# A change to a kernel

A Trainium2 kernel in raw Bass. Each change is traced through the code before it is run; then its result is given, and at the end why.

## The inputs

The reference program's inputs, by name, type and shape:

~~~text
x: float32 [16, 64, 256]
ctx_768: float32 [16, 1024, 192]
L0_xattn_Wq: float32 [256, 256]
L0_xattn_bq: float32 [256]
L0_xattn_Wk: float32 [256, 192]
L0_xattn_bk: float32 [256]
L0_xattn_Wv: float32 [256, 192]
L0_xattn_bv: float32 [256]
L0_attn_w_qkv: float32 [256, 768]
L0_attn_ln_w: float32 [256]
L0_attn_w_proj: float32 [256, 256]
L0_ffn_gate_w: float32 [8, 256]
L0_ffn_w1: float32 [8, 256, 704]
L0_ffn_w2: float32 [8, 704, 256]
L0_ffn_w3: float32 [8, 256, 704]
L0_ffn_sw1: float32 [256, 384]
L0_ffn_sw2: float32 [384, 256]
L0_ffn_sw3: float32 [256, 384]
L1_xattn_Wq: float32 [256, 256]
L1_xattn_bq: float32 [256]
L1_xattn_Wkv: float32 [512, 192]
L1_xattn_bkv: float32 [512]
L1_xattn_Wo: float32 [256, 256]
L1_xattn_bo: float32 [256]
L1_attn_attention_mask: int32 [4, 512]
L1_attn_ln_attn_g: float32 [256]
L1_attn_ln_attn_b: float32 [256]
L1_attn_Wq: float32 [256, 256]
L1_attn_bq: float32 [256]
L1_attn_Wk: float32 [256, 256]
L1_attn_bk: float32 [256]
L1_attn_Wv: float32 [256, 256]
L1_attn_bv: float32 [256]
L1_attn_ln_conv_g: float32 [256]
L1_attn_ln_conv_b: float32 [256]
L1_attn_conv_w: float32 [256, 64, 4]
L1_attn_conv_b: float32 [256]
L1_attn_ln_boom_g: float32 [256]
L1_attn_ln_boom_b: float32 [256]
L1_attn_Wb: float32 [1024, 256]
L1_attn_bb: float32 [1024]
L1_attn_Wu: float32 [256, 1024]
L1_attn_bu: float32 [256]
L1_ffn_router_W: float32 [256, 8]
L1_ffn_router_b: float32 [8]
L1_ffn_W1: float32 [8, 256, 1024]
L1_ffn_b1: float32 [8, 1024]
L1_ffn_W2: float32 [8, 1024, 256]
L1_ffn_b2: float32 [8, 256]
L2_xattn_Wq: float32 [256, 512]
L2_xattn_Wk: float32 [192, 512]
L2_xattn_Wv: float32 [192, 512]
L2_xattn_Wo: float32 [512, 256]
L2_xattn_bo: float32 [256]
L2_attn_theta_log: float32 [128]
L2_attn_nu_log: float32 [128]
L2_attn_gamma_log: float32 [128]
L2_attn_B_re: float32 [128, 256]
L2_attn_B_im: float32 [128, 256]
L2_attn_C_re: float32 [256, 128]
L2_attn_C_im: float32 [256, 128]
L2_attn_D: float32 [256]
L2_ffn_Wg: float32 [256, 8]
L2_ffn_bg: float32 [8]
L2_ffn_W1: float32 [8, 256, 1024]
L2_ffn_W2: float32 [8, 256, 1024]
L2_ffn_W3: float32 [8, 1024, 256]
L3_xattn_Wq: float32 [256, 512]
L3_xattn_Wk: float32 [192, 512]
L3_xattn_Wv: float32 [192, 512]
L3_xattn_Wo: float32 [512, 256]
L3_xattn_bo: float32 [256]
L3_attn_in_proj_w: float32 [256, 1024]
L3_attn_conv_w: float32 [512, 1, 3]
L3_attn_conv_b: float32 [512]
L3_attn_x_proj_w: float32 [512, 544]
L3_attn_dt_proj_w: float32 [512, 512]
L3_attn_dt_proj_b: float32 [512]
L3_attn_out_proj_w: float32 [512, 256]
L3_attn_A_log: float32 [512, 16]
L3_attn_D_param: float32 [512]
L3_ffn_k0: bool [512, 1024]
L3_ffn_k1: bool [1024, 1024]
L3_ffn_k2: bool [1024, 256]
L3_ffn_s0: float32 []
L3_ffn_s1: float32 []
L3_ffn_s2: float32 []
~~~

## The kernel

This version passes the check below. Parts that the changes do not touch are left out, as marked.

~~~python
import concourse.bass as bass
from concourse import mybir
from contextlib import ExitStack
F32 = mybir.dt.float32
F32R = mybir.dt.float32r
U8 = mybir.dt.uint8
I32 = mybir.dt.int32
ALU = mybir.AluOpType
ACT = mybir.ActivationFunctionType
AX = mybir.AxisListType
P = 128
B, S, D = 16, 64, 256
# ... lines 13 to 15 left out
SK, CC = 1024, 192
C1 = CC - P
KT = SK // P
HALF = 512
# ... lines 20 to 23 left out
class Chip:
    SEMS = 36
    def __init__(self, nc):
# ... lines 27 to 43 left out
        self.last_expert = [nc.alloc_semaphore(f"last_expert_{n}") for n in ("rows_out", "rows_spread", "marked", "made", "added")]
# ... lines 45 to 107 left out
    def tile(self, dve, j):
        n = self.n
        if self.ahead and j == NT - 1:
            return
        dve.bn_stats(self.raw[:, j, :], self.src[:, j, :]).then_inc(self.measured, 1)
        dve.wait_ge(self.measured, 2 * j + 1)
        dve.bn_aggr(n.mv[:, j, :], self.raw[:, j, :]).then_inc(self.measured, 1)
# ... lines 115 to 292 left out
class FirstKeys:
    UNITS = 6
    def __init__(self, chip, sb, w):
        self.ct0, self.ct1 = sb(P, SK), sb(P, SK)
        self.Wk0, self.Wv0, self.Wkv1, self.bk = sb(P, D), sb(P, D), sb(P, D), sb(P, DC)
        self.kT, self.v = sb(P, DC, SK), sb(P, KT, D)
        q = "L1_xattn_"
        self.loads = [(self.ct0[:, :], w["ctxT"][0, 0:P])] + [(self.ct1[g * C1:g * C1 + C1, :], w["ctxT"][0, P:CC]) for g in range(2)] + [
            (self.Wk0[:, :], w[q + "Wk"][0:P]), (self.Wkv1[0:C1, :], w[q + "Wk"][P:CC]),
            (self.Wv0[:, :], w[q + "Wv"][0:P]), (self.Wkv1[C1:P, :], w[q + "Wv"][P:CC]), (self.bk[:, :], w[q + "bk"])]
        self.filled, self.ready = chip.first_kv_filled, chip.first_kv_ready
    def products(self, pe, banks, units):
        for n in units:
            j, values, keys = n // 2, banks[n], banks[n + 1]
            pe.matmul(keys, self.Wkv1[0:C1, tile(j // 2)], self.ct1[0:C1, halves(j % 2)], start=True, stop=False)
            for t in range(2):
                pe.matmul(values[:, t * D:(t + 1) * D], self.ct1[C1:P, tile(2 * j + t)], self.Wkv1[C1:P, :],
                          start=(t == 0), stop=False)
            for t in range(2):
                ins = pe.matmul(values[:, t * D:(t + 1) * D], self.ct0[:, tile(2 * j + t)], self.Wv0[:, :],
                                start=False, stop=(t == 1))
            ins.then_inc(self.filled, 1)
            pe.matmul(keys, self.Wk0[:, tile(j // 2)], self.ct0[:, halves(j % 2)], start=False, stop=True
# ... lines 316 to 346 left out
class Features:
    def __init__(self, first, both, dve_copied, act_copied):
        self.first, self.both, self.dve_copied, self.act_copied = first, both, dve_copied, act_copied
    def wait(self, eng, h):
# ... lines 351 to 353 left out
        elif h and self.both:
            eng.wait_ge(self.dve_copied, 1)
            eng.wait_ge(self.act_copied, 1)
        elif h:
            eng.wait_ge(self.act_copied, DC)
def normed_jobs(chip, src, keep, dst, ident, jobs, loads=(), gain=None, twice=False, sets=(), setup=None, early=None,
# ... lines 360 to 368 left out
        by_scalar, by_vector, both, nbanks = LATE_BY_SCALAR, LATE_BY_VECTOR, True, nbanks + DC
    elif first:
        by_scalar, by_vector = (), tuple(range(first, NT))
    with Stage(chip) as st:
# ... lines 373 to 382 left out
        def turn_tiles(pe, tiles):
            for j in tiles:
                if j in by_scalar:
                    pe.wait_ge(act_normed, by_scalar.index(j) + 1)
                elif j in by_vector:
# ... lines 388 to 437 left out
        def _(dve):
# ... lines 439 to 442 left out
            elif first:
# ... lines 444 to 483 left out
        def _(act):
# ... lines 485 to 518 left out
            elif statistics:
# ... lines 520 to 649 left out
def halves(h):
    return slice(h * HALF, (h + 1) * HALF)
# ... lines 652 to 712 left out
def lru(chip, X, xn, xnT, ident, w, front, ahead):
# ... lines 714 to 716 left out
    with ExitStack() as es:
# ... lines 718 to 728 left out
        def recurrence(st, turned, banks, features, act_steps, statistics, next_norm):
            driven, steps, scanned, turned_early, parts_in, read_out, added = st.sems(7)
# ... lines 731 to 736 left out
            def on_pe(pe):
# ... lines 738 to 775 left out
                pe.wait_ge(added, 5)
            def on_dve(dve):
# ... lines 778 to 806 left out
                for j in range(NT):
                    dve.wait_ge(read_out, j + 1)
                    dve.tensor_tensor(X[:, j, :], X[:, j, :], out[j][:, 0:D], ALU.add).then_inc(added, 1)
                    dve.wait_ge(added, j + 1)
# ... lines 811 to 827 left out
def front_views(chip, *shapes):
    views, at = [], 0
    for shape in shapes:
# ... lines 831 to 836 left out
        elif len(shape) == 3:
# ... lines 838 to 846 left out
def tile(j):
    return slice(j * P, (j + 1) * P)
# ... lines 849 to 985 left out
def conv_pool_mlp(chip, X, xn, xnT, ident, w, front, ahead):
# ... lines 987 to 990 left out
    with ExitStack() as es:
# ... lines 992 to 1037 left out
        def pooled(st, turned, banks, features, act_steps, statistics, next_norm):
# ... lines 1039 to 1042 left out
            projected, evicted, queries_pooled, keyed, keys_pooled, valued, added = st.sems(7)
# ... lines 1044 to 1080 left out
            def on_dve(dve):
# ... lines 1082 to 1099 left out
                def by_values(j):
# ... lines 1101 to 1103 left out
                    if j >= 2:
                        dve.wait_ge(added, j - 1)
# ... lines 1106 to 1108 left out
                    dve.tensor_tensor(H[:, j, :], H[:, j, :], t_sb[j % 2][:, :], ALU.add).then_inc(added, 1)
                    dve.wait_ge(added, j + 1)
# ... lines 1111 to 1172 left out
        self.both = self.all_by_expert[:, :, :].rearrange("p e j -> p j e")
# ... lines 1174 to 1241 left out
def routed_experts(chip, X, xn, xnT, ident, logits, K, tables, width, gated, loads_of, ahead, shared=None, step=None, first_kv=None):
# ... lines 1243 to 1248 left out
    RING = 4
    with ExitStack() as es:
# ... lines 1251 to 1283 left out
        with Stage(chip) as st:
# ... lines 1285 to 1303 left out
            steps, ranked, numbered, placed, tabled, shifted, exp_done = st.sems(7)
# ... lines 1305 to 1308 left out
            (padded, turned, taken_ready, up_filled, silu_done, hid_ready, down_filled, given_ready,
             rest_filled, rest_done, first_added, added, earlier_written, all_written) = st.sems(14)
# ... lines 1311 to 1406 left out
            def _(pe):
# ... lines 1408 to 1490 left out
                else:
                    pe.wait_ge(added, 2)
# ... lines 1493 to 1495 left out
            def _(act):
# ... lines 1497 to 1508 left out
                choice.exponent(act).then_inc(exp_done, 1)
# ... lines 1510 to 1554 left out
            def _(dve):
# ... lines 1556 to 1591 left out
                dve.wait_ge(exp_done, 1)
# ... lines 1593 to 1619 left out
                def measure(j):
                    dve.wait_ge(*landed(j))
                    dve.scalar_tensor_tensor(out=X[:, j, :], in0=back[:, j, :], scalar=scale[:, 0, j:j + 1],
                                             in1=X[:, j, :], op0=ALU.mult, op1=ALU.add).then_inc(added, 1)
                    dve.wait_ge(added, j + 1)
# ... lines 1625 to 1683 left out
def capacity_experts(chip, X, xn, xnT, ident, w, front, ahead):
# ... lines 1685 to 1691 left out
    RING = 4
    with ExitStack() as es:
# ... lines 1694 to 1734 left out
        with Stage(chip) as st:
# ... lines 1736 to 1751 left out
            (turned, taken_ready, up_filled, silu_done, hid_ready, down_filled, out_ready, turned_back, given_ready,
             added, steps, ranked, numbered, placed, found, shifted, exp_done) = st.sems(17)
# ... lines 1754 to 1900 left out
            def _(act):
# ... lines 1902 to 1912 left out
                choice.exponent(act).then_inc(exp_done, 1)
# ... lines 1914 to 1931 left out
            def _(dve):
# ... lines 1933 to 1938 left out
                def add_early(j):
                    dve.wait_ge(chip.slots_gathered_early[j // 4], 64)
                    dve.scalar_tensor_tensor(out=X[:, j, :], in0=back_early[:, j, :], scalar=scale[:, 1, j:j + 1],
                                             in1=X[:, j, :], op0=ALU.mult, op1=ALU.add).then_inc(added, 1)
# ... lines 1943 to 1946 left out
                def add_gathered(j):
                    dve.wait_ge(*landed(j))
                    dve.wait_ge(added, j + 1)
                    dve.scalar_tensor_tensor(out=X[:, j, :], in0=back[:, j, :], scalar=kept_scale[:, j:j + 1],
                                             in1=X[:, j, :], op0=ALU.mult, op1=ALU.add).then_inc(added, 1)
                def measure(j):
                    dve.wait_ge(added, NT + j + 1)
# ... lines 1954 to 1981 left out
                dve.wait_ge(exp_done, 1)
# ... lines 1983 to 2008 left out
def one_head_xattn(chip, X, xn, xnT, ident, w, front, ahead):
    nc = chip.nc
    PAIRS, RING = NT, 4
    TURNED, PARTS = 4, 6
    with ExitStack() as es:
        sb = buffers(chip, es)
        ctx = [[sb(P, KT, CC) for _ in range(2)] for _ in range(RING)]
        ct0, ct1 = [[sb(P, SK) for _ in range(2)] for _ in range(RING)], [[sb(P, HALF) for _ in range(2)] for _ in range(RING)]
        q0, q1, of_bias = sb(P, T), sb(P, T), sb(P, PAIRS)
        weights = QueryWeights(chip, sb, front)
        out0, out1 = sb(P, D), sb(C1 + 1, D)
        def load_keys(sync, p):
            for x in range(2):
                b, r = 2 * p + x, p % RING
                sync.dma_start(ct0[r][x][:, :], w["ctxT"][b, 0:P]).then_inc(chip.keys_in[r], 16)
                for h in range(2):
                    sync.dma_start(ct1[r][x][h * C1:h * C1 + C1, :], w["ctxT"][b, P:CC, halves(h)]
# ... lines 2026 to 2029 left out
        def load_first(sync):
            chip.load_far(sync, [(out0[:, :], w["Wv"][0:P]), (out1[0:C1, :], w["Wv"][P:CC]), (out1[C1:C1 + 1, :], w["bv"])])
# ... lines 2032 to 2056 left out
        with Stage(chip) as st:
# ... lines 2058 to 2060 left out
            m0, m1 = st.sbuf(P, P), st.sbuf(C1 + 1, P)
# ... lines 2062 to 2065 left out
            acc_o, acc_m0, acc_m1 = acc_m[:, 0:CC], acc_m[:, D:D + P], acc_m[0:C1, D + P:D + 2 * P]
            acc_y = st.psum(P, HALF)
            (ones_ready, scored, max_ready, shift_ready, exp_done, turned, turned_copied, mixed_filled, inverse_ready,
             mixed_ready, mixed_turned, mixed_copied, y_filled, added, keys_turned, keys_by_act, keys_by_dve, rest_ready) = st.sems(18)
# ... lines 2070 to 2085 left out
            rest = [st.sbuf(P, 4, 2 * C1) for _ in range(2)]
            def keys_part(u):
                r, x, part = TURNED % RING, u // 3, u % 3
                return ct1[r][x][:, :] if part == 2 else ct0[r][x][:, halves(part)]
# ... lines 2090 to 2096 left out
            def _(pe):
# ... lines 2098 to 2114 left out
                def scores(p):
# ... lines 2116 to 2121 left out
                    if p >= 2:
                        pe.wait_ge(exp_done, p - 1)
                    for h in range(2):
                        for x in range(2):
                            b, to = 2 * p + x, slice(x * S, x * S + S)
                            pe.matmul(s[to, halves(h)], q0[:, b * S:b * S + S], ct0[r][x][:, halves(h)],
                                      start=True, stop=False)
                    for h in range(2):
                        for x in range(2):
                            b, to, at = 2 * p + x, slice(x * S, x * S + S), slice(h * C1, h * C1 + C1)
                            ins = pe.matmul(s[to, halves(h)], q1[at, b * S:b * S + S], ct1[r][x][at, :],
# ... lines 2133 to 2138 left out
                def turn(p):
                    pe.wait_ge(exp_done, p + 1)
# ... lines 2141 to 2145 left out
                def output(p):
# ... lines 2147 to 2149 left out
                    if p:
                        pe.wait_ge(added, p)
                    pe.matmul(acc_y[:, 0:D], m0[:, :], out0[:, :], start=True, stop=False)
                    pe.matmul(acc_y[:, 0:D], m1[:, :], out1[:, :], start=False, stop=True).then_inc(y_filled, 1)
                def mix(p):
                    r = p % RING
                    pe.wait_ge(chip.context_in[r], 32 * (p // RING) + 32)
                    pe.wait_ge(turned_copied, p + 1)
                    if p:
                        pe.wait_ge(mixed_copied, p)
                    for k in range(KT):
                        for x in range(2):
                            to = slice(x * S, x * S + S)
                            ins = pe.matmul(acc_o[to, :], probsT[p % 2][:, k, to], ctx[r][x][:, k, :],
                                            start=(k == 0), stop=(k == KT - 1))
                    ins.then_inc(mixed_filled, 1)
                for i in range(PAIRS + 3):
                    if i < PAIRS:
                        scores(i)
                    if i == PAIRS + 2:
                        pe.wait_ge(exp_done, PAIRS - 1)
# ... lines 2171 to 2177 left out
                    if 2 <= i <= PAIRS + 1:
                        mix(i - 2)
# ... lines 2180 to 2190 left out
            def _(act):
                chip.phases.sines(act)
                def exponent(p):
# ... lines 2194 to 2196 left out
                    act.activation(probs[p % 2][:, :], acc_s[p % 2][:, :], ACT.Exp, bias=shift[:, p:p + 1],
                                   accum_out=total[:, p:p + 1]).then_inc(exp_done, 1)
                def keep_mixed(p):
# ... lines 2200 to 2203 left out
                    act.copy(m1[0:C1, :], acc_m1).then_inc(mixed_copied, 1)
# ... lines 2205 to 2215 left out
            def _(dve):
# ... lines 2217 to 2236 left out
                def add(p):
                    dve.wait_ge(y_filled, p + 1)
                    dve.tensor_tensor(X[:, p, :], X[:, p, :], acc_y[:, 0:D], ALU.add).then_inc(added, 1)
                    dve.wait_ge(added, p + 1)
                    statistics.tile(dve, p)
                dve.memset(m1[C1:C1 + 1, :], 1.0).then_inc(ones_ready, 1)
                for i in range(PAIRS + 3):
# ... lines 2244 to 2251 left out
                    if 2 <= i <= PAIRS + 1:
                        dve.wait_ge(exp_done, i - 1)
# ... lines 2254 to 2343 left out
def attend_eight(chip, X, xn, xnT, q0, q1, Wv0, Wv1, Wo, bias, first, first_scores, w, ident, ahead):
# ... lines 2345 to 2349 left out
    with Stage(chip) as st:
        ct0, ct1, ctx = [first[0], st.sbuf(P, SK)], [first[1], st.sbuf(P, HALF)], [first[2], st.sbuf(P, KT, CC)]
# ... lines 2352 to 2364 left out
        (scored, part_most, most_ready, most_turned, top_ready, top_spread, spread_copied, shifted, exp_done, adding,
         partial_ready, summed, inverse_ready, mixed, mixed_copied, values_filled, values_ready, y_filled, added,
# ... lines 2367 to 2374 left out
        def _(sync):
            st.clear_other_set(sync)
            chip.load_far(sync, ahead)
            for b in range(1, B):
# ... lines 2379 to 2381 left out
                sync.dma_start(ct0[x][:, :], w["ctxT"][b, 0:P]).then_inc(keys_in[x], 16)
                for h in range(2):
                    sync.dma_start(ct1[x][h * C1:h * C1 + C1, :], w["ctxT"][b, P:CC, halves(h)]
# ... lines 2385 to 2390 left out
        def _(pool):
# ... lines 2392 to 2394 left out
            for p in range(PAIRS):
                t = probsT[p % 2]
                for n in range(2):
                    pool.wait_ge(exp_done, 2 * p + n + 1)
# ... lines 2399 to 2412 left out
        def _(pe):
            def scores(p):
# ... lines 2415 to 2417 left out
                elif y == 0:
                    pe.wait_ge(keys_in[x], 48 * ((b - 1) // 2) + 48)
                for n in range(2):
                    pe.wait_ge(shifted, 2 * p - 1 + n)
                    for i in range(2):
                        for h in range(2):
                            at, k = slice(h * C1, h * C1 + C1), 2 * n + i
                            pe.matmul(acc_s[:, 4 * n + 2 * h + i, :], ct1[x][at, tile(k)],
# ... lines 2426 to 2428 left out
                for n in range(KT):
                    ins = pe.matmul(acc_s[:, n, :], ct0[x][:, tile(key_tile(n))], q0[:, b, 4 * y:4 * y + 4, :],
# ... lines 2431 to 2445 left out
            def mix_wide(p, following):
# ... lines 2447 to 2449 left out
                elif y == 0:
# ... lines 2451 to 2453 left out
                for n in range(KT):
                    if n % 4 == 0:
                        pe.wait_ge(exp_done, 2 * p + n // 4 + 1)
# ... lines 2457 to 2462 left out
            def mix_rest(p):
                x, y = p // 2 % 2, p % 2
                for n in range(KT):
                    for s in range(2):
                        ins = pe.matmul(acc_m[s * C1:s * C1 + C1, 2 * P:3 * P], ctx[x][:, key_tile(n), P:CC],
# ... lines 2468 to 2482 left out
            def project_values_narrow(g):
                pe.wait_ge(mixed_copied, 4 * g + 4)
                if g:
                    pe.wait_ge(added, g)
                for i in range(HEADS // 2):
                    for s in range(2):
                        pe.matmul(acc_v[s * C1:s * C1 + C1, i, :], Wv0[:, i, s * C1:s * C1 + C1],
# ... lines 2490 to 2495 left out
            def project_out(g):
                pe.wait_ge(values_ready, g + 1)
                for i in range(HEADS // 2):
                    ins = pe.matmul(acc_y, values[:, i, :], Wo[:, i, :], start=(i == 0), stop=(i == HEADS // 2 - 1))
                ins.then_inc(y_filled, 1)
            for p in range(PAIRS + 3):
# ... lines 2502 to 2505 left out
                elif p < PAIRS:
                    scores(p)
                if p >= 6 and p % 4 == 2:
                    project_out((p - 6) // 4)
# ... lines 2510 to 2526 left out
        def _(act):
# ... lines 2528 to 2532 left out
            def exponent(p, n):
                t = probsT[p % 2][:, 4 * n:4 * n + 4, :]
                act.wait_ge(shifted, 2 * p + n + 1)
                act.activation(t, t, ACT.Exp).then_inc(exp_done, 1)
# ... lines 2537 to 2545 left out
            for p in range(PAIRS + 1):
                if p == 0:
                    act.sem_inc(spread_copied, 1)
                elif p < PAIRS:
# ... lines 2550 to 2562 left out
        def _(dve):
# ... lines 2564 to 2589 left out
            def add(g):
# ... lines 2591 to 2593 left out
                dve.tensor_tensor(X[:, g, :], X[:, g, :], acc_y, ALU.add).then_inc(added, 1)
                dve.wait_ge(added, g + 1)
                statistics.tile(dve, g)
            for p in range(PAIRS + 3):
# ... lines 2598 to 2602 left out
                elif p < PAIRS:
# ... lines 2604 to 2614 left out
class FirstScores:
    SCORES_AT, FIND_AT, TURN_AT, TOP_AT, SPREAD_AT, SHIFT_AT, FREE_AT = 14, 15, 16, 17, 18, 19, 22
    def __init__(self, chip, sb, ident, ct0, ct1, q0, q1):
        self.chip, self.ident, self.ct0, self.ct1, self.q0, self.q1 = chip, ident, ct0, ct1, q0, q1
# ... lines 2619 to 2630 left out
        self.before = [None] * 6 + [0, 1, 2, 3, None, None, 4, 5]
# ... lines 2632 to 2643 left out
    def score(self, pe, wait_written):
# ... lines 2645 to 2647 left out
        for n in range(KT):
            pe.matmul(self.acc_s[:, n, :], self.ct0[:, tile(n // 2 % 2 * 4 + n // 4 * 2 + n % 2)], self.q0[:, 0, 0:4, :],
                      start=(n % 2 == 0), stop=False)
        for n in range(2):
            for i in range(2):
                for h in range(2):
                    at = slice(h * C1, h * C1 + C1)
                    ins = pe.matmul(self.acc_s[:, 4 * n + 2 * h + i, :], self.ct1[at, tile(2 * n + i)], self.q1[at, 0, 0:4, :],
# ... lines 2656 to 2691 left out
def eight_head_xattn(chip, X, xn, xnT, ident, w, Wq, ahead):
# ... lines 2693 to 2695 left out
    with ExitStack() as es:
# ... lines 2697 to 2699 left out
        ct0, ct1, ctx = sb(P, SK), sb(P, HALF), sb(P, KT, CC)
        first_scores = FirstScores(chip, sb, ident, ct0, ct1, q0, q1)
        def first_batch(sync):
            sync.dma_start(ct0[:, :], w["ctxT"][0, 0:P]).then_inc(chip.first_keys_in, 16)
            for h in range(2):
                sync.dma_start(ct1[h * C1:h * C1 + C1, :], w["ctxT"][0, P:CC, halves(h)]).then_inc(chip.first_keys_in, 16)
# ... lines 2706 to 2745 left out
        attend_eight(chip, X, xn, xnT, q0, q1, Wv0, Wv1, Wo, bias, (ct0, ct1, ctx), first_scores, w, ident, ahead)
# ... lines 2747 to 2749 left out
def sixteen_head_xattn(chip, X, xn, xnT, ident, w, front, ahead):
    nc = chip.nc
    HEADS, DH = 16, 16
    QUADS, STEPS = B * 2, B * 4
    PER_BATCH = 4
    MORE = STEPS - FirstKeys.UNITS // 2
    UNITS = 4
    HT = KT // 2
    with ExitStack() as es:
# ... lines 2759 to 2761 left out
        kv = chip.first_kv
        Wk0, Wv0, Wkv1, bk = kv.Wk0, kv.Wv0, kv.Wkv1, kv.bk
# ... lines 2764 to 2766 left out
        def second_batch(sync):
            sync.dma_start(second_ct0[:, :], w["ctxT"][1, 0:P]).then_inc(chip.first_keys_in, 16)
            for g in range(2):
                sync.dma_start(second_ct1[g * C1:g * C1 + C1, :], w["ctxT"][1, P:CC]).then_inc(chip.first_keys_in, 16)
            chip.first_keys += 3
        def shifts(dve, chain):
            for m in range(DC):
                chain.link(dve.tensor_scalar(shift[:, m, :], side[:, :], bq[:, m:m + 1], None, ALU.mult))
        jobs = []
        for h in range(2):
            for m in range(DC):
                def write(eng, acc, m=m, h=h):
                    src = acc.rearrange("p (b s) -> p b s", s=S)
                    for t in range(2):
                        dst = a[:, 8 * h:8 * h + 8, m, t, :]
                        if is_scalar_engine(eng):
                            ins = eng.activation(dst, src, ACT.Identity, bias=shift[:, m, t:t + 1], scale=side[:, t:t + 1])
                        else:
                            ins = eng.tensor_scalar(dst, src, bq[:, m:m + 1], side[:, t:t + 1], ALU.add, ALU.mult)
                    return ins
                jobs.append((h, [(Wq[:, k, tile(m)], xnT[:, k, halves(h)]) for k in range(DC)], (P, HALF),
                             ("dve", "act")[m], write))
        normed_jobs(chip, X, xn, xnT, ident, jobs,
                    loads=[(Wo[:, :, :], w["Wo"]), (bias[:, :], w["bo"].partition_broadcast(P)),
                           (own[:, :], w["own_channels"]), (bv[:, :], w["bv"])], setup=shifts, also=second_batch,
                    then={"dve": lambda dve, done: chip.wait_far(dve)})
        with Stage(chip) as st:
            ct0, ct1 = [kv.ct0, second_ct0], [kv.ct1, second_ct1]
            kT = [kv.kT, st.sbuf(P, DC, SK)]
            v = [kv.v] + [st.sbuf(P, KT, D) for _ in range(2)]
            probs = [st.sbuf(P, UNITS, HALF) for _ in range(2)]
            probsT = st.sbuf(P, 2, UNITS, HT, P)
            negmax, total = st.sbuf(P, 2, 2, UNITS), st.sbuf(P, 2, 2, UNITS)
            low, gap, factor, part = st.sbuf(P, UNITS), st.sbuf(P, 2, UNITS), st.sbuf(P, 2, UNITS), st.sbuf(P, 2, UNITS)
            whole, inverse, weight = st.sbuf(P, UNITS), st.sbuf(P, UNITS), st.sbuf(P, 2, UNITS)
            spread, scale, scaled, both = st.sbuf(P, 2, P), st.sbuf(P, 2 * P), st.sbuf(P, 2 * P), st.sbuf(P, P)
            mT = [st.sbuf(P, DC, P) for _ in range(2)]
            acc_s = [st.psum(P, HALF) for _ in range(UNITS)]
            acc_t = [st.psum(P, HT, P) for _ in range(2)]
            acc_k = st.psum(P, HALF)
            acc_oy = st.psum(P, HALF)
            acc_o, acc_scale, acc_y = acc_oy[:, 0:2 * P], acc_oy[:, 2 * P:4 * P], acc_oy[:, 2 * P:4 * P]
            ctx_in = st.sems(2)
            (scored, max_ready, exp_done, turned, copied_by_dve, copied_by_act, mixed, low_ready, gap_ready, factor_ready,
             part_ready, whole_ready, inverse_ready, weight_ready, spread_ready, spread_turned, scale_ready, scaled_ready,
             both_ready, mixed_ready, y_filled, added, kv_filled, kv_ready, biased) = st.sems(25)
            statistics = Statistics(chip, st, X, twice=True)
            block = st.block()
            def bank(n):
                return acc_k[:, :] if n % 2 else acc_s[0][:, :]
            def after_first(n):
                return n - kv.UNITS
            @block.sync
            def _(sync):
                st.clear_other_set(sync)
                chip.load_far(sync, ahead)
                for b in range(2, B):
                    x = b % 2
                    sync.wait_ge(kv_filled, after_first(2 * PER_BATCH * (b - 1)))
                    sync.dma_start(ct0[x][:, :], w["ctxT"][b, 0:P]).then_inc(ctx_in[x], 16)
                    for g in range(2):
                        sync.dma_start(ct1[x][g * C1:g * C1 + C1, :], w["ctxT"][b, P:CC]).then_inc(ctx_in[x], 16)
                chip.wait_far(sync)
            @block.gpsimd
            def _(pool):
                pool.tensor_tensor(X[:, :, :], X[:, :, :], bias[:, :].unsqueeze(1).broadcast_to([P, NT, D]), ALU.add
                                   ).then_inc(biased, 1)
                def per_half(t):
                    return t[:, :].unsqueeze(1).broadcast_to([P, 2, UNITS])
                for q in range(QUADS):
                    x = q % 2
                    pool.wait_ge(low_ready, q + 1)
                    pool.tensor_tensor(gap[:, :, :], per_half(low), negmax[:, x, :, :], ALU.subtract).then_inc(gap_ready, 1)
                    pool.wait_ge(factor_ready, q + 1)
                    pool.tensor_tensor(part[:, :, :], factor[:, :, :], total[:, x, :, :], ALU.mult).then_inc(part_ready, 1)
                    pool.wait_ge(part_ready, q + 1)
                    pool.tensor_tensor(whole[:, :], part[:, 0, :], part[:, 1, :], ALU.add).then_inc(whole_ready, 1)
                    pool.wait_ge(inverse_ready, q + 1)
                    pool.tensor_tensor(weight[:, :, :], factor[:, :, :], per_half(inverse), ALU.mult).then_inc(weight_ready, 1)
                    pool.wait_ge(weight_ready, q + 1)
                    if q:
                        pool.wait_ge(spread_turned, q)
                    pool.tensor_tensor(spread[:, :, :].rearrange("p h (i d) -> p (h i) d", i=UNITS),
                                       weight[:, :, :].rearrange("p h i -> p (h i)").unsqueeze(2)
                                       .broadcast_to([P, 2 * UNITS, 2 * DH]),
                                       own[:, :].unsqueeze(1).broadcast_to([P, 2 * UNITS, 2 * DH]), ALU.mult
# ... lines 2853 to 2863 stand in the diff
                    if n == 2 * PER_BATCH:
# ... lines 2865 to 2873 stand in the diff
                    for t in range(2):
# ... lines 2875 to 2888 stand in the diff
                    for i in range(UNITS):
                        at = slice(32 * i, 32 * i + 32)
                        pe.matmul(acc_s[i][:, :], a[at, b, c, :, :], kT[b % 2][at, c, halves(h)], start=True, stop=True
                                  ).then_inc(scored, 1)
                def turn(s, i):
                    pe.wait_ge(exp_done, UNITS * s + i + 1)
                    if i >= 2:
                        pe.wait_ge(copied_by_dve, 3 * s + i - 1)
                    elif s and i == 1:
                        pe.wait_ge(copied_by_act, s)
                    elif s:
                        pe.wait_ge(copied_by_dve, 3 * s)
                    for k in range(HT):
                        ins = pe.transpose(acc_t[i % 2][:, k, :], probs[s % 2][:, i, tile(k)], ident[:, :])
# ... lines 2903 to 2915 stand in the diff
                            at = slice(32 * i, 32 * i + 32)
                            c0 = c * P + 32 * i
                            ins = pe.matmul(acc_o[at, h * P:h * P + P], v[b % 3][:, h * HT + k, c0:c0 + 32],
                                            probsT[:, s % 2, i, k, :], start=(k == 0), stop=(k == HT - 1))
                    ins.then_inc(mixed, 1)
                def turn_spread(q):
                    pe.wait_ge(spread_ready, q + 1)
                    if q:
                        pe.wait_ge(scale_ready, q)
                    for h in range(2):
                        ins = pe.transpose(acc_scale[:, h * P:h * P + P], spread[:, h, :], ident[:, :])
                    ins.then_inc(spread_turned, 1)
                def output(g):
                    pe.wait_ge(mixed_ready, 4 * g + 4)
                    for c in range(DC):
                        ins = pe.matmul(acc_y, mT[g % 2][:, c, :], Wo[:, c, :], start=(c == 0), stop=(c == DC - 1))
                    ins.then_inc(y_filled, 1)
# ... lines 2933 to 2943 stand in the diff
                        project(kv.UNITS + 2 * s)
                    if s >= 10 and s % 8 == 2:
                        output((s - 10) // 8)
                    if 1 <= s <= STEPS:
                        turn(s - 1, 2)
                        turn(s - 1, 3)
                idle_products(chip, pe, acc_s[0], 6)
            @block.scalar
# ... lines 2952 to 2958 stand in the diff
                        act.activation(kT[b % 2][:, j // 2, halves(j % 2)], bank(n), ACT.Identity,
                                       bias=bk[:, j // 2:j // 2 + 1]).then_inc(kv_ready, 1)
                    else:
                        if j == 0 and b >= 3:
                            act.wait_ge(mixed, PER_BATCH * (b - 2))
                        act.copy(v[b % 3][:, 2 * j:2 * j + 2, :], bank(n).rearrange("p (k d) -> p k d", k=2)
                                 ).then_inc(kv_ready, 1)
                def exponent(s, i):
                    x, h = s // 2 % 2, s % 2
                    act.wait_ge(max_ready, UNITS * s + i + 1)
                    if s >= 2:
                        act.wait_ge(turned, UNITS * (s - 2) + i + 1)
                    act.activation(probs[s % 2][:, i, :], acc_s[i][:, :], ACT.Exp, bias=negmax[:, x, h, i:i + 1],
                                   accum_out=total[:, x, h, i:i + 1]).then_inc(exp_done, 1)
                def factors(q):
                    act.wait_ge(gap_ready, q + 1)
                    if q:
                        act.wait_ge(weight_ready, q)
                    act.activation(factor[:, :, :], gap[:, :, :], ACT.Exp).then_inc(factor_ready, 1)
                def keep_last(s):
                    act.wait_ge(turned, UNITS * s + 4)
                    if s >= 2:
                        act.wait_ge(mixed, s - 1)
                    act.copy(probsT[:, s % 2, 3, :, :], acc_t[1][:, :, :]).then_inc(copied_by_act, 1)
                for s in range(STEPS + 1):
                    if s < STEPS:
                        for i in range(UNITS):
                            exponent(s, i)
# ... lines 2987 to 2994 stand in the diff
            @block.vector
            def _(dve):
                def largest(s, i):
                    dve.wait_ge(scored, UNITS * s + i + 1)
                    dve.tensor_reduce(negmax[:, s // 2 % 2, s % 2, i:i + 1], acc_s[i][:, :], AX.X, ALU.max, negate=True
                                      ).then_inc(max_ready, 1)
                def lowest(q):
                    x = q % 2
                    dve.wait_ge(max_ready, 2 * UNITS * (q + 1))
                    if q:
                        dve.wait_ge(gap_ready, q)
                    dve.tensor_tensor(low[:, :], negmax[:, x, 0, :], negmax[:, x, 1, :], ALU.min).then_inc(low_ready, 1)
                def keep(s, i):
                    dve.wait_ge(turned, UNITS * s + i + 1)
                    if s >= 2:
                        dve.wait_ge(mixed, s - 1)
                    dve.tensor_copy(probsT[:, s % 2, i, :, :], acc_t[i % 2][:, :, :]).then_inc(copied_by_dve, 1)
                def invert(q):
                    dve.wait_ge(whole_ready, q + 1)
                    dve.reciprocal(inverse[:, :], whole[:, :]).then_inc(inverse_ready, 1)
                def finish(q):
                    b, c = q // 2, q % 2
                    g, at = b // 2, b % 2 * S
                    dve.wait_ge(spread_turned, q + 1)
                    dve.tensor_copy(scale[:, :], acc_scale).then_inc(scale_ready, 1)
                    dve.wait_ge(scale_ready, q + 1)
                    dve.tensor_tensor(scaled[:, :], acc_o, scale[:, :], ALU.mult).then_inc(scaled_ready, 1)
                    dve.wait_ge(scaled_ready, q + 1)
                    dve.tensor_tensor(both[:, :], scaled[:, 0:P], scaled[:, P:2 * P], ALU.add).then_inc(both_ready, 1)
                    dve.wait_ge(both_ready, q + 1)
                    if g >= 2 and q % 4 == 0:
                        dve.wait_ge(y_filled, g - 1)
                    dve.scalar_tensor_tensor(out=mT[g % 2][:, c, at:at + S], in0=both[:, 0:S], scalar=bv[:, c:c + 1],
                                             in1=both[:, S:2 * S], op0=ALU.add, op1=ALU.add).then_inc(mixed_ready, 1)
                def add(g):
                    if g == 0:
                        dve.wait_ge(biased, 1)
                    dve.wait_ge(y_filled, g + 1)
                    dve.tensor_tensor(X[:, g, :], X[:, g, :], acc_y, ALU.add).then_inc(added, 1)
                    dve.wait_ge(added, g + 1)
                    statistics.tile(dve, g)
                for s in range(STEPS + 3):
                    if s < STEPS:
                        for i in range(UNITS):
                            largest(s, i)
                        if s % 2:
                            lowest(s // 2)
                    if 1 <= s <= STEPS:
                        keep(s - 1, 0)
                        keep(s - 1, 1)
                    if s >= 3 and s % 2 == 1:
                        finish((s - 3) // 2)
                    if s >= 2 and s % 2 == 0 and s // 2 <= QUADS:
                        invert(s // 2 - 1)
                    if s >= 10 and s % 8 == 2:
                        add((s - 10) // 8)
                    if 1 <= s <= STEPS:
                        keep(s - 1, 2)
                statistics.close(dve)
def selective_scan_front(chip, w):
    Win, cw, cb = front_views(chip, (DC, 4 * D), (4, 3), (4,))
    return (Win, cw, cb), [(Win[:, :, :], w["in_proj_w"]), (cw[:, :, :], w["conv_w"]), (cb, w["conv_b"])]
def selective_scan(chip, X, xn, xnT, ident, w, front, ahead):
    nc = chip.nc
    CH, NS = 512, 16
    C = CH // P
    with ExitStack() as es:
        sb = buffers(chip, es)
        u, gate, delta = (sb(P, C, T) for _ in range(3))
        brows = sb(P, NT, NS)
        Win, cw, cb = front
        A, Dp, dtb = sb(P, NS, C), sb(P, C), sb(P, C)
        Wo = sb(P, C, D)
        diag = [sb(P, NT, P) for _ in range(2)]
        decay = [sb(P, B, S) for _ in range(2)]
        odd = sb(P, DC, T)
        early = es.enter_context(ExitStack())
        Wx, Wdt = (buffers(chip, early)(P, C, n) for n in (2 * NS, CH))
        rows_dram = nc.dram_tensor("state_rows", [NS, T], F32, kind="Internal").ap()
        with ExitStack() as inner:
# ... lines 3075 to 3080 left out
            def prepared_by_halves(st, turned, banks, features, act_steps, statistics, next_norm):
                (filled, u_kept, act_kept, convolved, activated, links, projected, rows_kept, rows_turned, rows_ready, rates_ready,
                 magnitude, exp_done, raised, log_done, du_ready, turned_back, copied, last_copied, kept) = st.sems(20)
                RING, EARLY_GATES = 4, 2
# ... lines 3085 to 3105 left out
                def on_pe(pe):
                    def wait_bank(n):
# ... lines 3108 to 3112 left out
                        elif before < first_step:
                            pe.wait_ge(act_kept, before - C + 1)
                        elif before < late_gate:
# ... lines 3116 to 3181 left out
                def on_act(act, done):
# ... lines 3183 to 3195 left out
                    def exponents(h, m):
# ... lines 3197 to 3204 left out
                        act.activation(em, em, ACT.Exp, scale=-1.0).then_inc(exp_done, 1)
# ... lines 3206 to 3258 left out
                def on_dve(dve):
# ... lines 3260 to 3274 left out
                    def raise_by_one(q):
                        em, pm, z, _, _ = part(q)
                        dve.wait_ge(exp_done, q // 2 * C + q % 2 * 2 + 2)
# ... lines 3278 to 3319 left out
        ROUNDS, UNITS = C // 2 * NS, C * NS
        with Stage(chip) as st:
            crow = [st.sbuf(P, T) for _ in range(2)]
            QUADS, STATES = UNITS // 4, 8
# ... lines 3324 to 3326 left out
            (diag_ready, exp_done, driven, scanned, read_by_pool, read_by_dve, paired, summed, kept, gated, last_gated, projected,
             added) = st.sems(13)
# ... lines 3329 to 3336 left out
            def _(sync):
                st.clear_other_set(sync)
                for m in range(ROUNDS):
                    if m >= 2 and m % 2 == 0:
                        sync.wait_ge(read_by_pool, m)
                    elif m >= 2:
# ... lines 3343 to 3349 left out
            def _(pe):
# ... lines 3351 to 3382 left out
                def project_out(j, c):
                    return pe.matmul(out(j), u[:, c, tile(j)], Wo[:, c, :], start=(c == 0), stop=(c == C - 1))
                for j in range(EARLY):
                    if j % 2 == 0:
                        pe.wait_ge(scanned, UNITS - 1 + j // 2)
                    for c in range(2):
                        if j == 0:
                            pe.wait_ge(gated, c + 1)
                        project_out(j, c)
                pe.wait_ge(gated, C - 1)
                pe.wait_ge(last_gated, 1)
                for j in range(NT):
                    for c in range(2 if j < EARLY else 0, C):
                        ins = project_out(j, c)
                    ins.then_inc(projected, 1)
                pe.wait_ge(added, 1)
                idle_products(chip, pe, out(0), 4)
            @block.scalar
            def _(act):
# ... lines 3402 to 3407 left out
                def decays(n):
# ... lines 3409 to 3411 left out
                    act.activation(decay[n % 2][:, :, 1:S], delta[:, c, :].rearrange("p (b s) -> p b s", s=S)[:, :, 1:S],
                                   ACT.Exp, scale=A[:, s, c:c + 1]).then_inc(exp_done, 1)
# ... lines 3414 to 3421 left out
            def _(dve):
                def scan(n):
                    if n >= 2:
                        dve.wait_ge(exp_done, n - 1)
# ... lines 3426 to 3429 left out
                    elif p >= 0:
# ... lines 3431 to 3443 left out
                for n in range(UNITS):
# ... lines 3445 to 3447 left out
                    elif n % 4 == 3:
# ... lines 3449 to 3459 left out
                for j in range(NT):
                    dve.wait_ge(projected, j + 1)
                    dve.tensor_tensor(X[:, j, :], X[:, j, :], out(j), ALU.add).then_inc(added, 1)
                    dve.wait_ge(added, j + 1)
# ... lines 3464 to 3491 left out
def local_attention(chip, X, xn, xnT, ident, w, W, ahead):
# ... lines 3493 to 3495 left out
    with ExitStack() as es:
# ... lines 3497 to 3602 left out
        with Stage(chip) as st:
# ... lines 3604 to 3612 left out
            (scored, max_ready, shifted, exp_done, summed, inverted, normed, turned, turned_copied, mixed, mixed_copied,
             y_filled, added, late_kept) = st.sems(14)
# ... lines 3615 to 3635 left out
            def _(pe):
# ... lines 3637 to 3664 left out
                def mix(g):
                    pe.wait_ge(turned_copied, 2 * g + 2)
                    if g:
                        pe.wait_ge(mixed_copied, g)
                    else:
                        pe.wait_ge(late_kept, 4 * DC)
                    for c in range(DC):
                        for x in range(2):
                            for y in range(2):
                                for k in range(2):
                                    for n in range(2):
                                        t = 2 * y + k
                                        at = slice(n * S, n * S + S)
                                        ins = pe.matmul(acc_m[n][t * 32:t * 32 + 32, (2 * c + x) * S:(2 * c + x + 1) * S],
                                                        v[at, 2 * g + x, 4 * c + t, :],
                                                        probsT[g % 2][at, x, 2 * y + c, k * S:k * S + S],
                                                        start=True, stop=True)
                    ins.then_inc(mixed, 1)
                def output(g):
                    pe.wait_ge(mixed_copied, g + 1)
                    if g:
                        pe.wait_ge(added, g)
# ... lines 3687 to 3689 left out
                for i in range(GROUPS + 4):
# ... lines 3691 to 3694 left out
                    if 0 <= i - 3 < GROUPS:
                        mix(i - 3)
# ... lines 3697 to 3702 left out
            def _(act):
                def exponent(g):
                    act.wait_ge(shifted, g + 1)
                    act.activation(blocks(probs[g % 3]), blocks(probs[g % 3]), ACT.Exp).then_inc(exp_done, 1)
# ... lines 3707 to 3736 left out
            def _(dve):
# ... lines 3738 to 3747 left out
                def normalise(g):
                    t, n = blocks(probs[g % 3]), total[g % 2]
                    dve.wait_ge(exp_done, g + 1)
# ... lines 3751 to 3755 left out
                def add(g):
                    dve.wait_ge(y_filled, g + 1)
                    dve.tensor_tensor(X[:, g, :], X[:, g, :], acc_y[:, 0:D], ALU.add).then_inc(added, 1)
                    dve.wait_ge(added, g + 1)
# ... lines 3760 to 3823 left out
def layouts(inputs):
# ... lines 3825 to 3869 left out
    for p in ("L2_xattn_", "L3_xattn_"):
# ... lines 3871 to 3876 left out
        rest = np.zeros((2, C1, 4, 2, 64), np.float32)
# ... lines 3878 to 3885 left out
    for n, x in enumerate("kv"):
# ... lines 3887 to 3961 left out
~~~

## The check

Each version is built for the chip and then run in the instruction-level simulator with its race detector on. The run must end, and the outputs must be finite and agree with the reference within bounds. A version can fail by a data race, a semaphore race, a deadlock, NaN or inf, wrong values, a read of memory that it has not written, or a refusal by the build. The simulator fills memory that was never written with NaN and refuses most reads of bytes that still belong to an earlier tile.

## Change 1, to the kernel above

~~~diff
--- before.py
+++ after.py
@@ -2853,11 +2853,6 @@
                                        ).then_inc(spread_ready, 1)
             @block.tensor
             def _(pe):
-                def bank_free(n):
-                    if n % 2 == 0:
-                        pe.wait_ge(exp_done, UNITS * (after_first(n) // 2) + 1)
-                    elif after_first(n - 1) > 0:
-                        pe.wait_ge(kv_ready, after_first(n - 1))
                 def project(n):
                     j, x = n // 2 % PER_BATCH, n // 2 // PER_BATCH % 2
                     values, keys = bank(n), bank(n + 1)
@@ -2865,9 +2860,12 @@
                         pe.wait_ge(chip.first_keys_in, 16 * chip.first_keys)
                     elif j == 0:
                         pe.wait_ge(ctx_in[x], 48 * (n // 2 // PER_BATCH // 2))
-                    bank_free(n)
-                    bank_free(n + 1)
-                    pe.matmul(keys, Wkv1[0:C1, tile(j // 2)], ct1[x][0:C1, halves(j % 2)], start=True, stop=False)
+                    if after_first(n) > 0:
+                        pe.wait_ge(kv_ready, after_first(n) - 1)
+                    pe.matmul(keys, Wk0[:, tile(j // 2)], ct0[x][:, halves(j % 2)], start=True, stop=False)
+                    pe.wait_ge(exp_done, UNITS * (after_first(n) // 2) + 1)
+                    pe.matmul(keys, Wkv1[0:C1, tile(j // 2)], ct1[x][0:C1, halves(j % 2)], start=False, stop=True
+                              ).then_inc(kv_filled, 1)
                     for t in range(2):
                         pe.matmul(values[:, t * D:(t + 1) * D], ct1[x][C1:P, tile(2 * j + t)], Wkv1[C1:P, :],
                                   start=(t == 0), stop=False)
@@ -2875,14 +2873,12 @@
                         ins = pe.matmul(values[:, t * D:(t + 1) * D], ct0[x][:, tile(2 * j + t)], Wv0[:, :],
                                         start=False, stop=(t == 1))
                     ins.then_inc(kv_filled, 1)
-                    pe.matmul(keys, Wk0[:, tile(j // 2)], ct0[x][:, halves(j % 2)], start=False, stop=True
-                              ).then_inc(kv_filled, 1)
                 def scores(s):
                     b, c, h = s // 4, s % 4 // 2, s % 2
-                    if after_first(2 * s + 2) > 0:
-                        pe.wait_ge(kv_ready, after_first(2 * s + 2))
+                    if after_first(2 * s + 1) > 0:
+                        pe.wait_ge(kv_ready, after_first(2 * s + 1))
                     if 1 <= s <= MORE:
-                        pe.wait_ge(kv_ready, 2 * (s - 1) + 1)
+                        pe.wait_ge(kv_ready, 2 * s)
                     for i in range(UNITS):
                         if s:
                             pe.wait_ge(exp_done, UNITS * (s - 1) + i + 1)
@@ -2903,13 +2899,13 @@
                     ins.then_inc(turned, 1)
                 def mix(s):
                     b, c, h = s // 4, s % 4 // 2, s % 2
-                    if after_first(2 * PER_BATCH * b + 4 * h + 3) > 0:
-                        pe.wait_ge(kv_ready, after_first(2 * PER_BATCH * b + 4 * h + 3))
+                    if after_first(2 * PER_BATCH * b + 4 * h + 4) > 0:
+                        pe.wait_ge(kv_ready, after_first(2 * PER_BATCH * b + 4 * h + 4))
                     pe.wait_ge(copied_by_dve, 3 * s + 3)
                     pe.wait_ge(copied_by_act, s + 1)
-                    if s >= 2:
+                    if s >= 2 and h == 0:
                         pe.wait_ge(scaled_ready, s // 2)
-                    if s >= 9 and s % 8 == 1:
+                    if s >= 8 and s % 8 == 0:
                         pe.wait_ge(added, s // 8)
                     for k in range(HT):
                         for i in range(UNITS):
@@ -2933,11 +2929,12 @@
                 for s in range(STEPS + 3):
                     if s < STEPS:
                         scores(s)
+                    if s >= 3 and s % 2 == 1:
+                        mix(s - 3)
+                        mix(s - 2)
                     if 1 <= s <= STEPS:
                         turn(s - 1, 0)
                         turn(s - 1, 1)
-                    if 2 <= s < STEPS + 2:
-                        mix(s - 2)
                     if s >= 3 and s % 2 == 1:
                         turn_spread((s - 3) // 2)
                     if s < MORE:
@@ -2952,7 +2949,7 @@
             def _(act):
                 def project_out(n):
                     b, j = n // 2 // PER_BATCH, n // 2 % PER_BATCH
-                    act.wait_ge(kv_filled, after_first(n + 1))
+                    act.wait_ge(kv_filled, after_first(n + 2) if n % 2 == 0 else after_first(n))
                     if n % 2:
                         if j == 0 and b >= 2:
                             act.wait_ge(scored, UNITS * PER_BATCH * (b - 1))
@@ -2987,8 +2984,8 @@
                         if s % 2:
                             factors(s // 2)
                     if s < MORE:
+                        project_out(kv.UNITS + 2 * s + 1)
                         project_out(kv.UNITS + 2 * s)
-                        project_out(kv.UNITS + 2 * s + 1)
                     if s:
                         keep_last(s - 1)
                 statistics.root(act)
~~~

### Trace

1. The diff, hunk by hunk.
   - `bank_free` is removed. It held the `exp_done` and `kv_ready` waits.
   - `project(n)`: the key group in `acc_k` now runs whole and first (Wk0/ct0, then Wkv1/ct1). A `kv_ready` wait precedes it and an `exp_done` wait sits inside it. The values in `acc_s[0]` follow. `kv_filled` now counts keys, then values.
   - `scores(s)`: the `kv_ready` thresholds become `after_first(2s+1)` and `2s`.
   - `mix(s)`: the `kv_ready` threshold rises by one, `scaled_ready` is waited only for h == 0, and `added` is waited at s%8 == 0.
   - PE loop: `mix(s-3)` and `mix(s-2)` run together at odd s, before `turn`.
   - ACT: the `kv_filled` threshold is parity-dependent, and keys are evicted before values.

2. Constants: STEPS = 64, QUADS = 32, `kv.UNITS` = 6, MORE = 61, `after_first(n) = n - 6`. At step s, `project` gets n = 6+2s, so keys raise `kv_filled` to 2s+1 and values to 2s+2. ACT calls n = 7+2s first with threshold `after_first(n)` = 2s+1, then n = 6+2s with `after_first(n + 2)` = 2s+2. At s = 0 this is 1 then 2; at s = 30, 61 then 62; at s = 60, 121 then 122. `kv_ready` follows the same numbering. Each of these two semaphores has a single incrementing engine, in queue order.

3. Is `acc_k` overwritten before ACT has read it? The new wait is `pe.wait_ge(kv_ready, after_first(n) - 1)`, that is 2s-1. The keys of pair s-1 have count 2(s-1)+1 = 2s-1. At s = 1 it is 1; at s = 60, 119. At s = 0 there is no earlier pair in this stage, and the removed `bank_free(7)` also had a zero bound there; what frees the banks at stage entry is in left-out Stage code, and `scores(0)` takes its banks just as early. The key bank is guarded.

4. Is `acc_s[0]` free for the values? The wait `exp_done >= UNITS * (after_first(n) // 2) + 1` is 4s+1, which is `exponent(s,0)`, the last reader of that bank's scores; it waited on `max_ready` from `largest(s,0)`. The wait stands before every values matmul. In the other direction, `scores(s)` waits for `kv_ready` 2s, the values of pair s-1 having count 2(s-1)+2 = 2s. At s = 61 that is 122, the last count. Both directions hold.

5. Does splitting the key group hurt accumulation? Between start=True and stop=True in `acc_k` stands only a wait, and no other matmul enters that bank. The Trainium skill's PSUM page says `first_mm` clears only its own bank and quadrants. The first two values matmuls that follow use rows 64 to 127 but another bank, so they and the key matmuls are not two row tiles in one bank. The two key matmuls share rows 0 to 63. The sum is the same up to rounding.

6. Do the keys reach `scores` in time? `scores(s)` reads kT unit s%4 of batch s//4, which is n = 2s+1, pair s-3, key count 2s-5 = `after_first(2s+1)`. At s = 3 this is 1, at s = 63 it is 121. Overwriting of `kT[b%2]` keeps the `scored` wait of 16(b-1), covering batch b-2. The count is exact.

7. Does `mix` see its values? `v[b%3][:, h*HT+k]` spans tiles 4h to 4h+3, filled by j = 2h and 2h+1. The last is n = 8b+4h+2, whose values count is n-6+2 = `after_first(8b+4h+4)`. For mix(1) it is 2, for mix(63) it is 122. Overwriting of `v` still waits for `mixed` 4(b-2), set by mix(4b-9), which PE runs at step 4b-7, well before ACT's step 4b-3. Settled.

8. Are the context buffers reloaded too early, now that the last increment is on values? For b = 2 sync waits for `kv_filled` 2, meaning values of n = 6. The skill's tensor page says matmuls complete in program order, so the earlier key reads of ct0 and ct1 are finished. For b = 15 the bound is 106, pair 52's values, i.e. n = 110, batch 13's last unit. That is the right buffer.

9. Mix order against `acc_oy`. At s = 3: mix(0), mix(1), then `turn_spread(0)`; at s = 5: mix(2), mix(3). mix(2) waits for `scaled_ready` 1, which is `finish(0)` having read both halves of `acc_o`. mix(3) has h = 1 and no wait, but follows mix(2) on PE and belongs to the same quad, so the bound 1 is already met. At s = 65, mix(62) waits for 31, `finish(30)`. Mix(63)'s start clears bits in the bank over mix(62)'s quadrants, but mix(62)'s groups have ended and its data stays. DVE reads this quad only after `spread_turned`, issued after both mixes. No overlap remains.

10. `acc_y` shares that bank. `output(g)` runs at step 8g+10, `add(g)` on DVE at the same step. The next PE writer in the bank is mix(8g+8) at step 8g+11, which waits for `added` (8g+8)//8 = g+1. For g = 0: mix(8) at step 11 waits for 1. For g = 6: mix(56) at step 59 waits for 7. `output(7)` is at step 66 with no later mix. `output(g)` itself waits for `mixed_ready` 4g+4, so `finish(4g+3)`'s reads are past, and `finish(4g+4)` needs a spread turned at step 8g+11. The moved modulus matches the moved mix.

11. Deadlock question: keep and mix. `keep(s-1,0)` at DVE step s needs `mixed` s-2, mix(s-3). For odd s, PE runs that before `turn(s-1,0)`. For even s it ran at step s-1. Examples: step 3 needs 1, set at step 3; step 4 needs 2, also set at step 3. In reverse, mix(s-2) at odd s needs `copied_by_dve` 3(s-1) and `copied_by_act` s-1, both from step s-1, whose turns PE issued at s-1. Those copies need `mixed` s-3, mix(s-4), run at step s-2. No cycle appears.

12. Other loops. mix(s-3) needs `finish((s-5)/2)` from DVE step s-2. `project` at s waits for `exponent(s,0)`, which ACT issues before its `project_out`. ACT's `factors(q)` at step 2q+1 needs the pool's iteration q, whose predecessor needs `invert(q-1)` at DVE step 2q and `spread_turned` q-1 at PE step 2q-1. All point backwards in steps. Mix(8g+8) waits for `add(g)`, which waits for `output(g)` at the preceding PE step. The last trips, s = 64 (turns of 63), 65 (mix 62, 63, `turn_spread(31)`) and 66 (`output(7)`), drain in order.

13. Weighing: every renumbered threshold equals the count of its producer. The riskiest new access is mix(s) writing `acc_oy` without its own `scaled_ready` at h == 1 and with the shifted `added` wait. It is closed by `if s >= 2 and h == 0` preceding it on PE and by `s >= 8 and s % 8 == 0`. The forecast is that the version passes.

Verdict before the run: it passes the check (chance of passing: 94 in 100).

### Result

The version passed the check. It also gave the right result on a Trainium2 chip.

## Why change 1 passed

A near version failed with a data race:

~~~text
PsumBankConflict: PSUM bank conflict (core 0): PE WRITE(acc257) and the earlier DVE READ(acc257) both use PSUM bank 7, partitions 0-31, and nothing orders them: the earlier instruction is DVE instruction #581 and engine PE is only synchronized with DVE instructions through #579.
Prior Instruction I-9936 : DVE TensorTensor wait:S[stage_1_13]>=1 out=[dt.float32@x_tokens_set:[[2048, 128], [1, 256]]] in=[dt.float32@x_tokens_set:[[2048, 128], [1, 256]], dt.float32@acc257_set+256:[[512, 128], [1, 256]]] op=AluOpType.add  update:S[stage_1_12]++1
[cut]
~~~

From that version to this one:

~~~diff
--- before.py
+++ after.py
@@ -2906,4 +2906,6 @@
                     if s >= 2 and h == 0:
                         pe.wait_ge(scaled_ready, s // 2)
+                    if s >= 8 and s % 8 == 0:
+                        pe.wait_ge(added, s // 8)
                     for k in range(HT):
                         for i in range(UNITS):
@@ -2917,6 +2919,4 @@
                     if q:
                         pe.wait_ge(scale_ready, q)
-                    if q >= 4 and q % 4 == 0:
-                        pe.wait_ge(added, q // 4)
                     for h in range(2):
                         ins = pe.transpose(acc_scale[:, h * P:h * P + P], spread[:, h, :], ident[:, :])
~~~

The fragile place is the bank of `acc_oy`, which holds both the mixed values and `acc_y`. `output(g)` writes `acc_y` at step 8g+10 and `add(g)` reads it on DVE. The next PE write into that bank is now `mix(8g+8)`, first in step 8g+11, ahead of `turn_spread(4g+4)`. The line `pe.wait_ge(added, s // 8)` under `s >= 8 and s % 8 == 0` makes `mix(8)` wait for `added` 1, and `mix(56)` for 7.

The near version kept that wait in `turn_spread`, at q = 4, behind `mix(8)` and `mix(9)` on the queue. Of DVE's reads of that bank, `mix(8)` then waited only for those up to `scaled_ready` 4, from `finish(3)`, which DVE issues before `add(0)`; its `copied_by_dve` wait of 27 is also for a copy that DVE issues before `add(0)`. The message fits: the DVE add, updating `stage_1_12` after a wait for 1, is #581, and PE is ordered only through #579. The PE instruction is cut away; likely it is the first matmul of `mix(8)`.

The message names bank and partitions. The Trainium skill's PSUM page likewise forbids two engines on one bank and quadrant at once, disjoint columns included. So the different columns of `acc_o` and `acc_y` give no protection. With the wait in `mix`, `turn_spread` needs none, since it follows on PE.

The trace in hindsight. The forecast was right. Step 10 decided it: `mix(8)` at step 11 waits for `added` 1 and `mix(56)` at step 59 for 7, and the near version fails where this wait comes too late. Step 12 is false in "All point backwards in steps": `project` in step s waits for `exponent(s,0)` of the same step s. That wait closes because ACT issues the exponent before its `project_out`. The other counts recompute as written, among them 122 for `mix(63)`, 106 for the reload of batch 15 and 31 for `mix(62)`. Step 3 rested partly on left-out Stage code for the banks at stage entry; the pass settles that for the simulator, and the separate chip run gave the right result.

To carry over. When an accumulating step is moved ahead of another on the PE queue and both write one PSUM bank, check that the wait for the other engine's last read of that bank stands before whichever write now comes first, even if the columns differ.
